# A change to a kernel

A Trainium2 kernel in raw Bass. Each change is traced through the code before it is run; then its result is given, and at the end why.

## The inputs

From the reference program:

~~~python
kernel_name = 'mk_lm_tower_d1_tok_ids512_r4_8cd2f6'
~~~

The reference program's inputs, by name, type and shape:

~~~text
x: int32 [32, 256]
L0_tok_pe: float32 [1250, 128]
L0_attn_W: float32 [128, 384]
L0_attn_b: float32 [384]
L0_ffn_Wg: float32 [128, 8]
L0_ffn_W1: float32 [8, 128, 512]
L0_ffn_b1: float32 [8, 512]
L0_ffn_W2: float32 [8, 512, 128]
L0_ffn_b2: float32 [8, 128]
~~~

## The kernel

This version passes the check below.

~~~python
from contextlib import ExitStack
import numpy as np
import concourse.bass as bass
from concourse import mybir
F32 = mybir.dt.float32
F32R = mybir.dt.float32r
I32 = mybir.dt.int32
ALU = mybir.AluOpType
ACT = mybir.ActivationFunctionType
AX_X = mybir.AxisListType.X
P = 128
D = 128
SEQ = 256
BLK = 512
TILES = BLK // P
SEQS = BLK // SEQ
EXPERTS = 8
CHUNKS = 32
TOPK = 2
GAMMA = 0.984375
EPS = 1e-5
LAG = 4
ZBUFS = 4
SCORE_W = 3 * P
POOL_AT = {"rstd1": 1, "rstd2": 18, "exp": 24, "ids": 9, "gather": (10, 11, 12, 13)}
DVE_AT = {"stats1": 0, "moments1": 1, "norm1": 3, "xa_lo": 5, "out": 9, "v": 10, "att0": 12, "att1": 13,
          "att2": 14, "h_mid": 16, "stats2": 17, "moments2": 18, "norm2": 20, "x_lo": 22, "top": 24, "gate": 26}
ACT_AT = {"yT": 3, "xa_hi": 4, "q": 7, "k": 8, "x_hi": 21}
PE_AT = {"xaT": 5, "q": 7, "k": 8, "yT": 9, "v": 10, "scores0": 11, "scores1": 12, "attended": 16, "xT": 22,
         "logits": 24}
ROW_B1, ROW_BQKV, ROW_B2 = 0, CHUNKS, CHUNKS + 3
ROWS = ROW_B2 + EXPERTS
def attention_factors():
    chunk = np.arange(P) // 2
    gap = chunk[None, :] - chunk[:, None]
    diag = np.where(gap > 0, GAMMA ** (2.0 * np.maximum(gap, 0)), 0.0)
    off = GAMMA ** (2.0 * (gap + P // 2))
    between = np.concatenate([diag, off, diag], axis=1)
    norm = [np.sqrt(sum(GAMMA ** k for k in range(i + 1))) for i in range(3)]
    within = np.zeros((P, P))
    for s in range(P):
        for c in range(2):
            t = 2 * (s // 2) + c
            if t >= s:
                within[s, t] = GAMMA ** (t - s) / norm[1 + s % 2] / np.sqrt(float(D))
    return between.astype(np.float32), within.astype(np.float32)
def build(nc, tok, pe, w_qkv, b_qkv, w_gate, w1, b1, w2, b2, between_d, within_d, ident_d, out, gate_d):
    blocks = tok.shape[0] * tok.shape[1] // BLK
    tok_v = tok.rearrange("b (t p) -> p (b t)", p=P)
    out_v = out.rearrange("b (t p) d -> p (b t) d", p=P)
    ctx = ExitStack()
    with ctx:
        ctx.enter_context(nc.allow_non_contiguous_dma(reason="token ids and gate weights: 4-byte elements"))
        def sb(name, shape, dt=F32):
            return ctx.enter_context(nc.sbuf_tensor(name, shape, dt))
        def sem(name):
            return ctx.enter_context(nc.semaphore(name))
        w1_raw = sb("w1_raw", [P, CHUNKS, P])
        w1_hi = sb("w1_hi", [P, CHUNKS, P], F32R)
        w1_lo = sb("w1_lo", [P, CHUNKS, P], F32R)
        w2_sb = sb("w2_sb", [P, CHUNKS, D])
        wa_raw = sb("wa_raw", [P, 3 * D + EXPERTS])
        wa_hi = sb("wa_hi", [P, 3 * D + EXPERTS], F32R)
        wa_lo = sb("wa_lo", [P, 3 * D + EXPERTS], F32R)
        between = sb("between", [P, SCORE_W])
        within = sb("within", [P, P])
        ident = sb("ident", [P, P])
        rows = sb("rows", [ROWS, P])
        cols = sb("cols", [P, ROWS])
        b2_sum = sb("b2_sum", [P, 1])
        b2_twice = sb("b2_twice", [P, 1])
        bv = sb("bv", [P, D])
        minus_half = sb("minus_half", [P, TILES])
        eps = sb("eps", [P, TILES])
        euler = sb("euler", [P, TILES, TOPK])
        ids = sb("ids", [P, blocks * TILES], I32)
        ids_now = sb("ids_now", [P, TILES], I32)
        h_tok = sb("h_tok", [P, 2, TILES, D])
        stats = sb("stats", [P, TILES, 6])
        mean_var = sb("mean_var", [P, TILES, 2])
        var_eps = sb("var_eps", [P, TILES])
        rstd = sb("rstd", [P, TILES])
        xn = sb("xn", [P, TILES, D])
        xa_hi = sb("xa_hi", [P, BLK], F32R)
        xa_lo = sb("xa_lo", [P, BLK], F32R)
        qT = sb("qT", [P, BLK])
        kT = sb("kT", [P, BLK])
        v_sb = sb("v_sb", [P, TILES, D])
        att_in = sb("att_in", [P, TILES, P])
        att = sb("att", [P, SEQS, SCORE_W])
        att_sum = sb("att_sum", [P, TILES])
        att_abs = sb("att_abs", [P, TILES])
        att_den = sb("att_den", [P, TILES])
        att_rden = sb("att_rden", [P, TILES])
        h_mid = sb("h_mid", [P, 2, TILES, D])
        x_hi = sb("x_hi", [P, 2, BLK], F32R)
        x_lo = sb("x_lo", [P, 2, BLK], F32R)
        top = sb("top", [P, TILES, 8])
        top_rel = sb("top_rel", [P, TILES, TOPK])
        top_exp = sb("top_exp", [P, TILES, TOPK])
        top_sum = sb("top_sum", [P, TILES])
        top_rsum = sb("top_rsum", [P, TILES])
        gate = sb("gate", [P, TOPK, TILES])
        gate_all = sb("gate_all", [P, 2, TOPK, BLK])
        zs = sb("zs", [P, ZBUFS, TOPK, BLK])
        g = sb("g", [P, ZBUFS, TOPK, BLK])
        s = sb("s", [P, ZBUFS, BLK])
        yT = sb("yT", [P, BLK])
        o = sb("o", [P, TILES, D])
        z = [ctx.enter_context(nc.psum_tensor(f"z{i}", [P, BLK], F32)) for i in range(ZBUFS)]
        acc = [ctx.enter_context(nc.psum_tensor(f"acc{i}", [P, BLK], F32)) for i in range(2)]
        even = ctx.enter_context(nc.psum_tensor("even", [P, BLK], F32))
        odd = ctx.enter_context(nc.psum_tensor("odd", [P, BLK], F32))
        wa_in, w1_in, w2_in, const_in, rows_in = (sem(n) for n in ("wa_in", "w1_in", "w2_in", "const_in", "rows_in"))
        wa_hi_ok, wa_lo_ok, w1_hi_ok, w1_lo_ok = (sem(n) for n in ("wa_hi_ok", "wa_lo_ok", "w1_hi_ok", "w1_lo_ok"))
        cols_psum, cols_ok, b2_ok, b2_twice_ok, pool_consts = (
            sem(n) for n in ("cols_psum", "cols_ok", "b2_ok", "b2_twice_ok", "pool_consts"))
        first_ids_in, ids_in, ids_now_ok, rows_gathered = sem("first_ids_in"), sem("ids_in"), sem("ids_now_ok"), sem("rows_gathered")
        ln = [{n: sem(f"ln{w}_{n}") for n in ("stats", "moments", "var_eps", "rstd", "normed")} for w in (1, 2)]
        xaT_psum, xa_hi_ok, xa_lo_ok = sem("xaT_psum"), sem("xa_hi_ok"), sem("xa_lo_ok")
        q_psum, q_ok, k_psum, k_ok, v_psum, v_ok = (
            sem(n) for n in ("q_psum", "q_ok", "k_psum", "k_ok", "v_psum", "v_ok"))
        scores, att_in_ok, att_abs_ok, att_den_ok, att_rden_ok, att_between, att_ok = (
            sem(n) for n in ("scores", "att_in_ok", "att_abs_ok", "att_den_ok", "att_rden_ok", "att_between", "att_ok"))
        attended, h_mid_ok = sem("attended"), sem("h_mid_ok")
        xT_psum, x_hi_ok, x_lo_ok = sem("xT_psum"), sem("x_hi_ok"), sem("x_lo_ok")
        logits, top_ok, top_rel_ok, top_exp_ok, top_sum_ok, top_rsum_ok, gate_ok = (
            sem(n) for n in ("logits", "top_ok", "top_rel_ok", "top_exp_ok", "top_sum_ok", "top_rsum_ok", "gate_ok"))
        gate_out, gate_in = sem("gate_out"), sem("gate_in")
        z_ok, zs_ok, g_ok, s_ok = sem("z_ok"), sem("zs_ok"), sem("g_ok"), sem("s_ok")
        mixed, yT_ok, y_psum, o_ok, stored = (sem(n) for n in ("mixed", "yT_ok", "y_psum", "o_ok", "stored"))
        def run_blocks(body_of):
            eng, body = body_of
            body(0, 0)
            body(1, 1)
            with eng.Fori(1, blocks // 2 - 1) as j:
                body(j * 2, 0)
                body(j * 2 + 1, 1)
            body(blocks - 2, 0, rows_left=False)
            body(blocks - 1, 1, rows_left=False, front_left=False)
        def first(b, n=1):
            return isinstance(b, int) and b < n
        block = ctx.enter_context(nc.Block())
        @block.sync
        def _(sp):
            def spread_gate(a, par):
                sp.wait_ge(gate_ok, a + 1)
                sp.dma_start(gate_d[par].rearrange("k (t p) -> p k t", p=P), gate[:]).then_inc(gate_out, 16)
                sp.wait_ge(gate_out, a * 16 + 16)
                if not first(a, 2):
                    sp.wait_ge(zs_ok, a * CHUNKS - CHUNKS)
                sp.dma_start(gate_all[:, par], gate_d[par:par + 1].broadcast_to([P, TOPK, BLK])).then_inc(gate_in, 16)
            def store(b):
                sp.wait_ge(o_ok, b + 1)
                sp.dma_start(out_v[:, bass.ds(b * TILES, TILES), :], o[:]).then_inc(stored, 16)
            sp.dma_start(ids[:, 0:TILES], tok_v[:, 0:TILES]).then_inc(first_ids_in, 16)
            sp.dma_start(ident[:], ident_d).then_inc(const_in, 16)
            sp.dma_start(wa_raw[:, 0:3 * D], w_qkv).then_inc(wa_in, 16)
            sp.dma_start(wa_raw[:, 3 * D:], w_gate).then_inc(wa_in, 16)
            sp.dma_start(rows[ROW_BQKV:ROW_B2, :], b_qkv.rearrange("(r d) -> r d", d=P)).then_inc(rows_in, 16)
            sp.dma_start(rows[ROW_B1:ROW_BQKV, :], b1.rearrange("e (c f) -> (e c) f", f=P)).then_inc(rows_in, 16)
            sp.dma_start(rows[ROW_B2:ROWS, :], b2).then_inc(rows_in, 16)
            sp.dma_start(bv[:], b_qkv[2 * D:3 * D].rearrange("(o d) -> o d", o=1).broadcast_to([P, D])
                         ).then_inc(const_in, 16)
            sp.dma_start(between[:], between_d).then_inc(const_in, 16)
            sp.dma_start(within[:], within_d).then_inc(const_in, 16)
            sp.dma_start(w1_raw[:].rearrange("p (e c) f -> p e (c f)", e=EXPERTS),
                         w1.rearrange("e d f -> d e f")).then_inc(w1_in, 16)
            sp.dma_start(ids[:, TILES:], tok_v[:, TILES:]).then_inc(ids_in, 16)
            sp.dma_start(w2_sb[:], w2.rearrange("e (c f) d -> f (e c) d", f=P)).then_inc(w2_in, 16)
            spread_gate(0, 0)
            def body(b, par, rows_left=True, front_left=True):
                if not first(b):
                    store(b - 1)
                if front_left:
                    spread_gate(b + 1, 1 - par)
            run_blocks((sp, body))
            store(blocks - 1)
            sp.wait_ge(stored, 16 * blocks)
        @block.gpsimd
        def _(pool):
            def take_ids(a):
                if not first(a, 2):
                    pool.wait_ge(rows_gathered, a * (16 * TILES))
                pool.tensor_copy(ids_now[:], ids[:, bass.ds(a * TILES, TILES)]).then_inc(ids_now_ok, 1)
            def await_ids(a):
                pool.wait_ge(ids_now_ok, a + 1)
                if not first(a, 2):
                    pool.wait_ge(h_mid_ok, a - 1)
            def gather(a, par, t):
                pool.indirect_dma_start(out=h_tok[:, par, t, :], out_offset=None, in_=pe,
                                        in_offset=bass.IndirectOffsetOnAxis(ap=ids_now[:, t:t + 1], axis=0)
                                        ).then_inc(rows_gathered, 16)
            def rstd_of(w, a):
                pool.wait_ge(ln[w]["moments"], a * TILES + TILES)
                pool.tensor_tensor(var_eps[:], mean_var[:, :, 1], eps[:], ALU.add).then_inc(ln[w]["var_eps"], 1)
                pool.wait_ge(ln[w]["var_eps"], a + 1)
                pool.tensor_tensor(rstd[:], var_eps[:], minus_half[:], ALU.pow).then_inc(ln[w]["rstd"], 1)
            def exps(a):
                pool.wait_ge(top_rel_ok, a + 1)
                pool.tensor_tensor(top_exp[:], euler[:], top_rel[:], ALU.pow).then_inc(top_exp_ok, 1)
            def add(b, c):
                pool.wait_ge(g_ok, b * CHUNKS + (c + 1))
                if not (first(b) and c < ZBUFS):
                    pool.wait_ge(mixed, b * CHUNKS + (c - ZBUFS + 1))
                pool.tensor_tensor(s[:, c % ZBUFS, :], g[:, c % ZBUFS, 0, :], g[:, c % ZBUFS, 1, :],
                                   ALU.add).then_inc(s_ok, 1)
            pool.memset(minus_half[:], -0.5).then_inc(pool_consts, 1)
            pool.memset(eps[:], EPS).then_inc(pool_consts, 1)
            pool.memset(euler[:], float(np.e)).then_inc(pool_consts, 1)
            pool.wait_ge(first_ids_in, 16)
            take_ids(0)
            await_ids(0)
            for t in range(TILES):
                gather(0, 0, t)
            rstd_of(0, 0)
            pool.wait_ge(ids_in, 16)
            pool.wait_ge(rows_gathered, 16 * TILES)
            take_ids(1)
            await_ids(1)
            for t in range(TILES):
                gather(1, 1, t)
            rstd_of(1, 0)
            exps(0)
            def body(b, par, rows_left=True, front_left=True):
                for c in range(CHUNKS):
                    if rows_left and c == POOL_AT["gather"][0]:
                        await_ids(b + 2)
                    add(b, c)
                    if rows_left and c == POOL_AT["ids"]:
                        take_ids(b + 2)
                    if front_left and c == POOL_AT["rstd1"]:
                        rstd_of(0, b + 1)
                    if rows_left and c in POOL_AT["gather"]:
                        gather(b + 2, par, POOL_AT["gather"].index(c))
                    if front_left and c == POOL_AT["rstd2"]:
                        rstd_of(1, b + 1)
                    if front_left and c == POOL_AT["exp"]:
                        exps(b + 1)
            run_blocks((pool, body))
        @block.scalar
        def _(act):
            b1_col, b_col = cols[:, ROW_B1:ROW_BQKV], cols[:, ROW_BQKV:ROW_B2]
            def round_off(dst, src, done):
                act.activation(dst, src, ACT.Copy).then_inc(done, 1)
            def xa_high(a):
                act.wait_ge(xaT_psum, a + 1)
                round_off(xa_hi[:], even[:], xa_hi_ok)
            def project(a, psum, psum_ok, dst, ok, bias):
                act.wait_ge(psum_ok, a + 1)
                act.activation(dst[:], psum[:], ACT.Identity, bias=bias).then_inc(ok, 1)
            def x_high(a, par):
                act.wait_ge(xT_psum, a + 1)
                round_off(x_hi[:, par, :], even[:], x_hi_ok)
            def y_bias(b, par):
                act.wait_ge(mixed, b * CHUNKS + CHUNKS)
                if not first(b):
                    act.wait_ge(y_psum, b)
                act.activation(yT[:], acc[par][:], ACT.Identity, bias=b2_twice[:, 0:1]).then_inc(yT_ok, 1)
            def gelus(b, c):
                act.wait_ge(zs_ok, b * CHUNKS + (c + 1))
                if not (first(b) and c < ZBUFS):
                    act.wait_ge(s_ok, b * CHUNKS + (c - ZBUFS + 1))
                act.activation(g[:, c % ZBUFS], zs[:, c % ZBUFS], ACT.Gelu,
                               bias=b1_col[:, c:c + 1]).then_inc(g_ok, 1)
            act.wait_ge(wa_in, 32)
            round_off(wa_hi[:], wa_raw[:], wa_hi_ok)
            act.wait_ge(cols_psum, 1)
            act.activation(cols[:], odd[:, 0:ROWS], ACT.Copy).then_inc(cols_ok, 1)
            act.wait_ge(cols_ok, 1)
            xa_high(0)
            act.wait_ge(w1_in, 16)
            for e in range(EXPERTS):
                part = slice(e * CHUNKS // EXPERTS, (e + 1) * CHUNKS // EXPERTS)
                round_off(w1_hi[:, part], w1_raw[:, part], w1_hi_ok)
                if e == 0:
                    project(0, odd, q_psum, qT, q_ok, b_col[:, 0:1])
                    project(0, even, k_psum, kT, k_ok, b_col[:, 1:2])
            x_high(0, 0)
            act.wait_ge(b2_twice_ok, 1)
            def body(b, par, rows_left=True, front_left=True):
                for c in range(CHUNKS):
                    gelus(b, c)
                    if c == ACT_AT["yT"] and not first(b):
                        y_bias(b - 1, 1 - par)
                    if not front_left:
                        continue
                    if c == ACT_AT["xa_hi"]:
                        xa_high(b + 1)
                    if c == ACT_AT["q"]:
                        project(b + 1, odd, q_psum, qT, q_ok, b_col[:, 0:1])
                    if c == ACT_AT["k"]:
                        project(b + 1, even, k_psum, kT, k_ok, b_col[:, 1:2])
                    if c == ACT_AT["x_hi"]:
                        x_high(b + 1, 1 - par)
            run_blocks((act, body))
            y_bias(blocks - 1, 1)
        @block.vector
        def _(dve):
            def statistics(w, a, src, ready, count):
                dve.wait_ge(ready, count)
                for t in range(TILES):
                    dve.bn_stats(stats[:, t, :], src[:, t, :]).then_inc(ln[w]["stats"], 1)
            def await_statistics(w, a):
                dve.wait_ge(ln[w]["stats"], a * TILES + TILES)
            def moments(w, a):
                for t in range(TILES):
                    dve.bn_aggr(mean_var[:, t, :], stats[:, t, :]).then_inc(ln[w]["moments"], 1)
            def normalise(w, a, src):
                dve.wait_ge(ln[w]["rstd"], a + 1)
                for t in range(TILES):
                    dve.tensor_scalar(xn[:, t, :], src[:, t, :], mean_var[:, t, 0:1], rstd[:, t:t + 1],
                                      ALU.subtract, ALU.mult).then_inc(ln[w]["normed"], 1)
            def low(dst, psum, hi, hi_ok, count, done):
                dve.wait_ge(hi_ok, count)
                dve.tensor_tensor(dst, psum, hi.bitcast(F32), ALU.subtract).then_inc(done, 1)
            def v_bias(a):
                dve.wait_ge(v_psum, a + 1)
                dve.tensor_tensor(v_sb[:], even[:].rearrange("p (t d) -> p t d", t=TILES),
                                  bv[:].rearrange("p (o d) -> p o d", o=1).broadcast_to([P, TILES, D]), ALU.add
                                  ).then_inc(v_ok, 1)
            def diagonal(n):
                at = (n % 2) * 2 * P
                return slice(at, at + P)
            def att_seq(a, r):
                bank = (odd, even)[r]
                dve.wait_ge(scores, a * SEQS + (r + 1))
                for n in (2 * r, 2 * r + 1):
                    dve.tensor_tensor_reduce(att_in[:, n, :], bank[:, diagonal(n)], within[:], 1.0, 0.0,
                                             ALU.mult, ALU.add, att_sum[:, n:n + 1]).then_inc(att_in_ok, 1)
                dve.tensor_tensor(att[:, r, :], bank[:, 0:SCORE_W], between[:], ALU.mult).then_inc(att_between, 1)
            def att_norm(a):
                dve.wait_ge(att_in_ok, a * TILES + TILES)
                dve.scalar_tensor_tensor(out=att_abs[:], in0=att_sum[:], scalar=-1.0, in1=att_sum[:],
                                         op0=ALU.mult, op1=ALU.max).then_inc(att_abs_ok, 1)
                dve.wait_ge(att_abs_ok, a + 1)
                dve.tensor_scalar(att_den[:], att_abs[:], 1.0, None, ALU.max).then_inc(att_den_ok, 1)
                dve.wait_ge(att_den_ok, a + 1)
                dve.reciprocal(att_rden[:], att_den[:]).then_inc(att_rden_ok, 1)
                dve.wait_ge(att_rden_ok, a + 1)
                for n in range(TILES):
                    here = att[:, n // 2, diagonal(n)]
                    dve.wait_ge(att_between, a * SEQS + (n // 2 + 1))
                    dve.scalar_tensor_tensor(out=here, in0=att_in[:, n, :], scalar=att_rden[:, n:n + 1], in1=here,
                                             op0=ALU.mult, op1=ALU.add).then_inc(att_ok, 1)
            def residual(a, par):
                dve.wait_ge(attended, a + 1)
                dve.tensor_tensor(h_mid[:, par], odd[:].rearrange("p (t d) -> p t d", t=TILES), h_tok[:, par],
                                  ALU.add).then_inc(h_mid_ok, 1)
            def await_logits(a):
                dve.wait_ge(logits, a + 1)
            def top_two(a):
                for t in range(TILES):
                    dve.max(top[:, t, :], odd[:, t * EXPERTS:(t + 1) * EXPERTS]).then_inc(top_ok, 1)
                dve.wait_ge(top_ok, a * TILES + TILES)
                dve.tensor_tensor(top_rel[:], top[:, :, 0:TOPK], top[:, :, 0:1].broadcast_to([P, TILES, TOPK]),
                                  ALU.subtract).then_inc(top_rel_ok, 1)
            def gates(a):
                dve.wait_ge(top_exp_ok, a + 1)
                dve.tensor_tensor(top_sum[:], top_exp[:, :, 0], top_exp[:, :, 1], ALU.add).then_inc(top_sum_ok, 1)
                dve.wait_ge(top_sum_ok, a + 1)
                dve.reciprocal(top_rsum[:], top_sum[:]).then_inc(top_rsum_ok, 1)
                dve.wait_ge(top_rsum_ok, a + 1)
                if not first(a):
                    dve.wait_ge(gate_out, a * 16)
                dve.tensor_tensor(gate[:], top_exp[:].rearrange("p t k -> p k t"),
                                  top_rsum[:].rearrange("p (o t) -> p o t", o=1).broadcast_to([P, TOPK, TILES]),
                                  ALU.mult).then_inc(gate_ok, 1)
            def finish(b, par):
                dve.wait_ge(y_psum, b + 1)
                if not first(b):
                    dve.wait_ge(stored, b * 16)
                dve.tensor_tensor(o[:], odd[:].rearrange("p (t d) -> p t d", t=TILES), h_mid[:, par],
                                  ALU.add).then_inc(o_ok, 1)
            def scale(b, par, c):
                if c == 0:
                    dve.wait_ge(gate_in, b * 16 + 16)
                dve.wait_ge(z_ok, b * CHUNKS + (c + 1))
                if not (first(b) and c < ZBUFS):
                    dve.wait_ge(g_ok, b * CHUNKS + (c - ZBUFS + 1))
                both = z[c % ZBUFS][:].rearrange("p (o n) -> p o n", o=1).broadcast_to([P, TOPK, BLK])
                dve.tensor_tensor(zs[:, c % ZBUFS], both, gate_all[:, par], ALU.mult).then_inc(zs_ok, 1)
            statistics(0, 0, h_tok[:, 0], rows_gathered, 16 * TILES)
            await_statistics(0, 0)
            moments(0, 0)
            normalise(0, 0, h_tok[:, 0])
            low(wa_lo[:], wa_raw[:], wa_hi[:], wa_hi_ok, 1, wa_lo_ok)
            dve.wait_ge(cols_ok, 1)
            dve.reduce_sum(b2_sum[:], cols[:, ROW_B2:ROWS], AX_X).then_inc(b2_ok, 1)
            dve.wait_ge(b2_ok, 1)
            dve.tensor_scalar(b2_twice[:], b2_sum[:], float(TOPK), None, ALU.mult).then_inc(b2_twice_ok, 1)
            low(xa_lo[:], even[:], xa_hi[:], xa_hi_ok, 1, xa_lo_ok)
            dve.wait_ge(const_in, 64)
            def w1_low(e):
                part = slice(e * CHUNKS // EXPERTS, (e + 1) * CHUNKS // EXPERTS)
                low(w1_lo[:, part], w1_raw[:, part], w1_hi[:, part], w1_hi_ok, e + 1, w1_lo_ok)
            v_bias(0)
            att_seq(0, 0)
            att_seq(0, 1)
            att_norm(0)
            for e in range(EXPERTS // 2):
                w1_low(e)
            residual(0, 0)
            statistics(1, 0, h_mid[:, 0], h_mid_ok, 1)
            await_statistics(1, 0)
            moments(1, 0)
            normalise(1, 0, h_mid[:, 0])
            for e in range(EXPERTS // 2, EXPERTS):
                w1_low(e)
            low(x_lo[:, 0], even[:], x_hi[:, 0], x_hi_ok, 1, x_lo_ok)
            await_logits(0)
            top_two(0)
            gates(0)
            def body(b, par, rows_left=True, front_left=True):
                a, nxt = b + 1, 1 - par
                for c in range(CHUNKS):
                    if front_left and c == DVE_AT["moments1"]:
                        await_statistics(0, a)
                    if front_left and c == DVE_AT["moments2"]:
                        await_statistics(1, a)
                    if front_left and c == DVE_AT["top"]:
                        await_logits(a)
                    scale(b, par, c)
                    if c == DVE_AT["out"] and not first(b):
                        finish(b - 1, nxt)
                    if not front_left:
                        continue
                    if c == DVE_AT["stats1"]:
                        statistics(0, a, h_tok[:, nxt], rows_gathered, a * (16 * TILES) + 16 * TILES)
                    if c == DVE_AT["moments1"]:
                        moments(0, a)
                    if c == DVE_AT["norm1"]:
                        normalise(0, a, h_tok[:, nxt])
                    if c == DVE_AT["xa_lo"]:
                        low(xa_lo[:], even[:], xa_hi[:], xa_hi_ok, a + 1, xa_lo_ok)
                    if c == DVE_AT["v"]:
                        v_bias(a)
                    if c == DVE_AT["att0"]:
                        att_seq(a, 0)
                    if c == DVE_AT["att1"]:
                        att_seq(a, 1)
                    if c == DVE_AT["att2"]:
                        att_norm(a)
                    if c == DVE_AT["h_mid"]:
                        residual(a, nxt)
                    if c == DVE_AT["stats2"]:
                        statistics(1, a, h_mid[:, nxt], h_mid_ok, a + 1)
                    if c == DVE_AT["moments2"]:
                        moments(1, a)
                    if c == DVE_AT["norm2"]:
                        normalise(1, a, h_mid[:, nxt])
                    if c == DVE_AT["x_lo"]:
                        low(x_lo[:, nxt], even[:], x_hi[:, nxt], x_hi_ok, a + 1, x_lo_ok)
                    if c == DVE_AT["top"]:
                        top_two(a)
                    if c == DVE_AT["gate"]:
                        gates(a)
            run_blocks((dve, body))
            finish(blocks - 1, 1)
        @block.tensor
        def _(te):
            def passes(psum, w_hi, w_lo, m_hi, m_lo):
                te.matmul(psum, w_hi, m_hi, start=True, stop=False)
                te.matmul(psum, w_hi, m_lo, start=False, stop=False)
                return te.matmul(psum, w_lo, m_hi, start=False, stop=True)
            def turn(a, normed, bank, bank_free, free_count, done):
                if free_count is not None:
                    te.wait_ge(bank_free, free_count)
                te.wait_ge(normed, a * TILES + TILES)
                for t in range(TILES):
                    tr = te.transpose(bank[:, t * P:(t + 1) * P], xn[:, t, :], ident[:])
                tr.then_inc(done, 1)
            def xa_turn(a):
                turn(a, ln[0]["normed"], even, x_lo_ok, None if first(a) else a, xaT_psum)
            def query(a):
                te.wait_ge(xa_lo_ok, a + 1)
                if not first(a):
                    te.wait_ge(top_rel_ok, a)
                passes(odd[:], wa_hi[:, 0:D], wa_lo[:, 0:D], xa_hi[:], xa_lo[:]).then_inc(q_psum, 1)
            def key(a):
                passes(even[:], wa_hi[:, D:2 * D], wa_lo[:, D:2 * D], xa_hi[:], xa_lo[:]).then_inc(k_psum, 1)
            def y_turn(b, bank_read, count):
                te.wait_ge(bank_read, count)
                te.wait_ge(yT_ok, b + 1)
                for t in range(TILES):
                    tr = te.transpose(odd[:, t * P:(t + 1) * P], yT[:, t * P:(t + 1) * P], ident[:])
                tr.then_inc(y_psum, 1)
            def value(a):
                te.wait_ge(k_ok, a + 1)
                for t in range(TILES):
                    tok_t = slice(t * P, (t + 1) * P)
                    mm = passes(even[:, tok_t], xa_hi[:, tok_t], xa_lo[:, tok_t], wa_hi[:, 2 * D:3 * D],
                                wa_lo[:, 2 * D:3 * D])
                mm.then_inc(v_psum, 1)
            def score(a, r):
                if r == 0:
                    te.wait_ge(q_ok, a + 1)
                    te.wait_ge(k_ok, a + 1)
                    if not first(a):
                        te.wait_ge(o_ok, a - 1)
                else:
                    te.wait_ge(v_ok, a + 1)
                bank, at = (odd, even)[r], r * SEQ
                te.matmul(bank[:, 0:2 * P], kT[:, at:at + P], qT[:, at:at + 2 * P], start=True, stop=True)
                te.matmul(bank[:, 2 * P:3 * P], kT[:, at + P:at + 2 * P], qT[:, at + P:at + 2 * P],
                          start=True, stop=True).then_inc(scores, 1)
            def attend(a):
                te.wait_ge(v_ok, a + 1)
                te.wait_ge(att_ok, a * TILES + TILES)
                for r in range(SEQS):
                    at, t0 = r * SEQ, 2 * r
                    te.matmul(odd[:, at:at + P], att[:, r, 0:P], v_sb[:, t0, :], start=True, stop=True)
                    te.matmul(odd[:, at + P:at + 2 * P], att[:, r, P:2 * P], v_sb[:, t0, :], start=True, stop=False)
                    mm = te.matmul(odd[:, at + P:at + 2 * P], att[:, r, 2 * P:3 * P], v_sb[:, t0 + 1, :],
                                   start=False, stop=True)
                mm.then_inc(attended, 1)
            def x_turn(a):
                turn(a, ln[1]["normed"], even, None, None, xT_psum)
            def logit(a, par):
                te.wait_ge(x_lo_ok, a + 1)
                for t in range(TILES):
                    tok_t = slice(t * P, (t + 1) * P)
                    mm = passes(odd[:, t * EXPERTS:(t + 1) * EXPERTS], x_hi[:, par, tok_t], x_lo[:, par, tok_t],
                                wa_hi[:, 3 * D:], wa_lo[:, 3 * D:])
                mm.then_inc(logits, 1)
            def hidden(b, par, c):
                if not (first(b) and c < ZBUFS):
                    te.wait_ge(zs_ok, b * CHUNKS + (c - ZBUFS + 1))
                passes(z[c % ZBUFS][:], w1_hi[:, c, :], w1_lo[:, c, :], x_hi[:, par], x_lo[:, par]).then_inc(z_ok, 1)
            def mix(b, par, c):
                te.wait_ge(s_ok, b * CHUNKS + (c + 1))
                if c == 0 and not first(b, 2):
                    te.wait_ge(yT_ok, b - 1)
                te.matmul(acc[par][:], w2_sb[:, c, :], s[:, c % ZBUFS, :], start=c == 0, stop=c == CHUNKS - 1
                          ).then_inc(mixed, 1)
            te.wait_ge(const_in, 64)
            te.wait_ge(rows_in, 48)
            te.transpose(odd[:, 0:ROWS], rows[:], ident[0:ROWS, 0:ROWS]).then_inc(cols_psum, 1)
            xa_turn(0)
            te.wait_ge(wa_lo_ok, 1)
            te.wait_ge(cols_ok, 1)
            query(0)
            key(0)
            value(0)
            score(0, 0)
            score(0, 1)
            attend(0)
            x_turn(0)
            logit(0, 0)
            te.wait_ge(w1_lo_ok, EXPERTS)
            te.wait_ge(w2_in, 16)
            def body(b, par, rows_left=True, front_left=True):
                a, nxt = b + 1, 1 - par
                for c in range(CHUNKS):
                    hidden(b, par, c)
                    if c >= LAG:
                        mix(b, par, c - LAG)
                    elif not first(b):
                        mix(b - 1, nxt, CHUNKS + c - LAG)
                    if c == PE_AT["yT"] and not first(b):
                        if front_left:
                            y_turn(b - 1, q_ok, a + 1)
                        else:
                            y_turn(b - 1, top_rel_ok, b + 1)
                    if not front_left:
                        continue
                    if c == PE_AT["xaT"]:
                        xa_turn(a)
                    if c == PE_AT["q"]:
                        query(a)
                    if c == PE_AT["k"]:
                        key(a)
                    if c == PE_AT["v"]:
                        value(a)
                    if c == PE_AT["scores0"]:
                        score(a, 0)
                    if c == PE_AT["scores1"]:
                        score(a, 1)
                    if c == PE_AT["attended"]:
                        attend(a)
                    if c == PE_AT["xT"]:
                        x_turn(a)
                    if c == PE_AT["logits"]:
                        logit(a, nxt)
            run_blocks((te, body))
            for c in range(CHUNKS - LAG, CHUNKS):
                mix(blocks - 1, 1, c)
            y_turn(blocks - 1, o_ok, blocks - 1)
_INS = ["x", "L0_tok_pe", "L0_attn_W", "L0_attn_b", "L0_ffn_Wg", "L0_ffn_W1", "L0_ffn_b1", "L0_ffn_W2", "L0_ffn_b2"]
def kernel(**inputs):
    import concourse.bacc as bacc
    from concourse.bass_utils import run_bass_kernel_spmd
    nc = bacc.Bacc("TRN2", target_bir_lowering=False, num_devices=1)
    arrays = {f"in_{n}": np.ascontiguousarray(inputs[n]) for n in _INS}
    between, within = attention_factors()
    arrays.update(const_between=between, const_within=within, const_ident=np.eye(P, dtype=np.float32))
    args = [nc.dram_tensor(n, a.shape, mybir.dt.from_np(a.dtype), kind="ExternalInput").ap() for n, a in arrays.items()]
    shape = (*inputs["x"].shape, D)
    out = nc.dram_tensor("out_h", shape, F32, kind="ExternalOutput").ap()
    gate_d = nc.dram_tensor("gate_by_token", (2, TOPK, BLK), F32, kind="Internal").ap()
    build(nc, *args, out, gate_d)
    r = run_bass_kernel_spmd(nc, [arrays], core_ids=[0])
    return r.results[0]["out_h"]
~~~

## The check

Each version is built for the chip and then run in the instruction-level simulator with its race detector on. The run must end, and the outputs must be finite and agree with the reference within bounds. A version can fail by a data race, a semaphore race, a deadlock, NaN or inf, wrong values, a read of memory that it has not written, or a refusal by the build. The simulator fills memory that was never written with NaN and refuses most reads of bytes that still belong to an earlier tile.

## Change 1, to the kernel above

~~~diff
--- before.py
+++ after.py
@@ -19,15 +19,16 @@
 TOPK = 2
 GAMMA = 0.984375
 EPS = 1e-5
-LAG = 4
+LAG = 6
 ZBUFS = 4
+SBUFS = 8
 SCORE_W = 3 * P
-POOL_AT = {"rstd1": 1, "rstd2": 18, "exp": 24, "ids": 9, "gather": (10, 11, 12, 13)}
-DVE_AT = {"stats1": 0, "moments1": 1, "norm1": 3, "xa_lo": 5, "out": 9, "v": 10, "att0": 12, "att1": 13,
-          "att2": 14, "h_mid": 16, "stats2": 17, "moments2": 18, "norm2": 20, "x_lo": 22, "top": 24, "gate": 26}
-ACT_AT = {"yT": 3, "xa_hi": 4, "q": 7, "k": 8, "x_hi": 21}
-PE_AT = {"xaT": 5, "q": 7, "k": 8, "yT": 9, "v": 10, "scores0": 11, "scores1": 12, "attended": 16, "xT": 22,
-         "logits": 24}
+POOL_AT = {"rstd1": 0, "rstd2": 17, "exp": 23, "ids": 7, "gather": (8, 10, 12, 14)}
+DVE_AT = {"stats1": 0, "moments1": 1, "norm1": 4, "out": 10, "v": 11, "att0": 13, "att1": 14,
+          "att2": 15, "h_mid": 17, "stats2": 18, "moments2": 19, "norm2": 21, "x_lo": 24, "top": 25, "gate": 28}
+ACT_AT = {"yT": 5, "xaT": 6, "q": 8, "k": 9, "x_hi": 23}
+PE_AT = {"xaT": 6, "q": 8, "k": 9, "yT": 10, "v": 11, "scores0": 12, "scores1": 13, "attended": 17, "xT": 23,
+         "logits": 25}
 ROW_B1, ROW_BQKV, ROW_B2 = 0, CHUNKS, CHUNKS + 3
 ROWS = ROW_B2 + EXPERTS
 def attention_factors():
@@ -59,9 +60,7 @@
         w1_hi = sb("w1_hi", [P, CHUNKS, P], F32R)
         w1_lo = sb("w1_lo", [P, CHUNKS, P], F32R)
         w2_sb = sb("w2_sb", [P, CHUNKS, D])
-        wa_raw = sb("wa_raw", [P, 3 * D + EXPERTS])
-        wa_hi = sb("wa_hi", [P, 3 * D + EXPERTS], F32R)
-        wa_lo = sb("wa_lo", [P, 3 * D + EXPERTS], F32R)
+        wa = sb("wa", [P, 3 * D + EXPERTS])
         between = sb("between", [P, SCORE_W])
         within = sb("within", [P, P])
         ident = sb("ident", [P, P])
@@ -71,6 +70,7 @@
         b2_twice = sb("b2_twice", [P, 1])
         bv = sb("bv", [P, D])
         minus_half = sb("minus_half", [P, TILES])
+        warm = sb("warm", [P, TILES])
         eps = sb("eps", [P, TILES])
         euler = sb("euler", [P, TILES, TOPK])
         ids = sb("ids", [P, blocks * TILES], I32)
@@ -81,8 +81,7 @@
         var_eps = sb("var_eps", [P, TILES])
         rstd = sb("rstd", [P, TILES])
         xn = sb("xn", [P, TILES, D])
-        xa_hi = sb("xa_hi", [P, BLK], F32R)
-        xa_lo = sb("xa_lo", [P, BLK], F32R)
+        xaT = sb("xaT", [P, BLK])
         qT = sb("qT", [P, BLK])
         kT = sb("kT", [P, BLK])
         v_sb = sb("v_sb", [P, TILES, D])
@@ -93,6 +92,7 @@
         att_den = sb("att_den", [P, TILES])
         att_rden = sb("att_rden", [P, TILES])
         h_mid = sb("h_mid", [P, 2, TILES, D])
+        xT = sb("xT", [P, BLK])
         x_hi = sb("x_hi", [P, 2, BLK], F32R)
         x_lo = sb("x_lo", [P, 2, BLK], F32R)
         top = sb("top", [P, TILES, 8])
@@ -104,7 +104,7 @@
         gate_all = sb("gate_all", [P, 2, TOPK, BLK])
         zs = sb("zs", [P, ZBUFS, TOPK, BLK])
         g = sb("g", [P, ZBUFS, TOPK, BLK])
-        s = sb("s", [P, ZBUFS, BLK])
+        s = sb("s", [P, SBUFS, BLK])
         yT = sb("yT", [P, BLK])
         o = sb("o", [P, TILES, D])
         z = [ctx.enter_context(nc.psum_tensor(f"z{i}", [P, BLK], F32)) for i in range(ZBUFS)]
@@ -112,18 +112,19 @@
         even = ctx.enter_context(nc.psum_tensor("even", [P, BLK], F32))
         odd = ctx.enter_context(nc.psum_tensor("odd", [P, BLK], F32))
         wa_in, w1_in, w2_in, const_in, rows_in = (sem(n) for n in ("wa_in", "w1_in", "w2_in", "const_in", "rows_in"))
-        wa_hi_ok, wa_lo_ok, w1_hi_ok, w1_lo_ok = (sem(n) for n in ("wa_hi_ok", "wa_lo_ok", "w1_hi_ok", "w1_lo_ok"))
+        w1_hi_ok, w1_lo_ok = sem("w1_hi_ok"), sem("w1_lo_ok")
+        warmed = sem("warmed")
         cols_psum, cols_ok, b2_ok, b2_twice_ok, pool_consts = (
             sem(n) for n in ("cols_psum", "cols_ok", "b2_ok", "b2_twice_ok", "pool_consts"))
         first_ids_in, ids_in, ids_now_ok, rows_gathered = sem("first_ids_in"), sem("ids_in"), sem("ids_now_ok"), sem("rows_gathered")
         ln = [{n: sem(f"ln{w}_{n}") for n in ("stats", "moments", "var_eps", "rstd", "normed")} for w in (1, 2)]
-        xaT_psum, xa_hi_ok, xa_lo_ok = sem("xaT_psum"), sem("xa_hi_ok"), sem("xa_lo_ok")
+        xaT_psum, xaT_ok = sem("xaT_psum"), sem("xaT_ok")
         q_psum, q_ok, k_psum, k_ok, v_psum, v_ok = (
             sem(n) for n in ("q_psum", "q_ok", "k_psum", "k_ok", "v_psum", "v_ok"))
         scores, att_in_ok, att_abs_ok, att_den_ok, att_rden_ok, att_between, att_ok = (
             sem(n) for n in ("scores", "att_in_ok", "att_abs_ok", "att_den_ok", "att_rden_ok", "att_between", "att_ok"))
         attended, h_mid_ok = sem("attended"), sem("h_mid_ok")
-        xT_psum, x_hi_ok, x_lo_ok = sem("xT_psum"), sem("x_hi_ok"), sem("x_lo_ok")
+        xT_psum, xT_ok, x_hi_ok, x_lo_ok = sem("xT_psum"), sem("xT_ok"), sem("x_hi_ok"), sem("x_lo_ok")
         logits, top_ok, top_rel_ok, top_exp_ok, top_sum_ok, top_rsum_ok, gate_ok = (
             sem(n) for n in ("logits", "top_ok", "top_rel_ok", "top_exp_ok", "top_sum_ok", "top_rsum_ok", "gate_ok"))
         gate_out, gate_in = sem("gate_out"), sem("gate_in")
@@ -155,8 +156,8 @@
                 sp.dma_start(out_v[:, bass.ds(b * TILES, TILES), :], o[:]).then_inc(stored, 16)
             sp.dma_start(ids[:, 0:TILES], tok_v[:, 0:TILES]).then_inc(first_ids_in, 16)
             sp.dma_start(ident[:], ident_d).then_inc(const_in, 16)
-            sp.dma_start(wa_raw[:, 0:3 * D], w_qkv).then_inc(wa_in, 16)
-            sp.dma_start(wa_raw[:, 3 * D:], w_gate).then_inc(wa_in, 16)
+            sp.dma_start(wa[:, 0:3 * D], w_qkv).then_inc(wa_in, 16)
+            sp.dma_start(wa[:, 3 * D:], w_gate).then_inc(wa_in, 16)
             sp.dma_start(rows[ROW_BQKV:ROW_B2, :], b_qkv.rearrange("(r d) -> r d", d=P)).then_inc(rows_in, 16)
             sp.dma_start(rows[ROW_B1:ROW_BQKV, :], b1.rearrange("e (c f) -> (e c) f", f=P)).then_inc(rows_in, 16)
             sp.dma_start(rows[ROW_B2:ROWS, :], b2).then_inc(rows_in, 16)
@@ -164,6 +165,7 @@
                          ).then_inc(const_in, 16)
             sp.dma_start(between[:], between_d).then_inc(const_in, 16)
             sp.dma_start(within[:], within_d).then_inc(const_in, 16)
+            sp.wait_ge(rows_gathered, 16 * TILES)
             sp.dma_start(w1_raw[:].rearrange("p (e c) f -> p e (c f)", e=EXPERTS),
                          w1.rearrange("e d f -> d e f")).then_inc(w1_in, 16)
             sp.dma_start(ids[:, TILES:], tok_v[:, TILES:]).then_inc(ids_in, 16)
@@ -201,9 +203,9 @@
                 pool.tensor_tensor(top_exp[:], euler[:], top_rel[:], ALU.pow).then_inc(top_exp_ok, 1)
             def add(b, c):
                 pool.wait_ge(g_ok, b * CHUNKS + (c + 1))
-                if not (first(b) and c < ZBUFS):
-                    pool.wait_ge(mixed, b * CHUNKS + (c - ZBUFS + 1))
-                pool.tensor_tensor(s[:, c % ZBUFS, :], g[:, c % ZBUFS, 0, :], g[:, c % ZBUFS, 1, :],
+                if not (first(b) and c < SBUFS):
+                    pool.wait_ge(mixed, b * CHUNKS + (c - SBUFS + 1))
+                pool.tensor_tensor(s[:, c % SBUFS, :], g[:, c % ZBUFS, 0, :], g[:, c % ZBUFS, 1, :],
                                    ALU.add).then_inc(s_ok, 1)
             pool.memset(minus_half[:], -0.5).then_inc(pool_consts, 1)
             pool.memset(eps[:], EPS).then_inc(pool_consts, 1)
@@ -243,15 +245,16 @@
             b1_col, b_col = cols[:, ROW_B1:ROW_BQKV], cols[:, ROW_BQKV:ROW_B2]
             def round_off(dst, src, done):
                 act.activation(dst, src, ACT.Copy).then_inc(done, 1)
-            def xa_high(a):
+            def xa_copy(a):
                 act.wait_ge(xaT_psum, a + 1)
-                round_off(xa_hi[:], even[:], xa_hi_ok)
+                act.activation(xaT[:], even[:], ACT.Copy).then_inc(xaT_ok, 1)
             def project(a, psum, psum_ok, dst, ok, bias):
                 act.wait_ge(psum_ok, a + 1)
                 act.activation(dst[:], psum[:], ACT.Identity, bias=bias).then_inc(ok, 1)
             def x_high(a, par):
                 act.wait_ge(xT_psum, a + 1)
                 round_off(x_hi[:, par, :], even[:], x_hi_ok)
+                act.activation(xT[:], even[:], ACT.Copy).then_inc(xT_ok, 1)
             def y_bias(b, par):
                 act.wait_ge(mixed, b * CHUNKS + CHUNKS)
                 if not first(b):
@@ -263,12 +266,12 @@
                     act.wait_ge(s_ok, b * CHUNKS + (c - ZBUFS + 1))
                 act.activation(g[:, c % ZBUFS], zs[:, c % ZBUFS], ACT.Gelu,
                                bias=b1_col[:, c:c + 1]).then_inc(g_ok, 1)
-            act.wait_ge(wa_in, 32)
-            round_off(wa_hi[:], wa_raw[:], wa_hi_ok)
+            act.wait_ge(pool_consts, 3)
+            act.activation(warm[:], eps[:], ACT.Gelu).then_inc(warmed, 1)
             act.wait_ge(cols_psum, 1)
             act.activation(cols[:], odd[:, 0:ROWS], ACT.Copy).then_inc(cols_ok, 1)
             act.wait_ge(cols_ok, 1)
-            xa_high(0)
+            xa_copy(0)
             act.wait_ge(w1_in, 16)
             for e in range(EXPERTS):
                 part = slice(e * CHUNKS // EXPERTS, (e + 1) * CHUNKS // EXPERTS)
@@ -285,8 +288,8 @@
                         y_bias(b - 1, 1 - par)
                     if not front_left:
                         continue
-                    if c == ACT_AT["xa_hi"]:
-                        xa_high(b + 1)
+                    if c == ACT_AT["xaT"]:
+                        xa_copy(b + 1)
                     if c == ACT_AT["q"]:
                         project(b + 1, odd, q_psum, qT, q_ok, b_col[:, 0:1])
                     if c == ACT_AT["k"]:
@@ -384,29 +387,25 @@
             await_statistics(0, 0)
             moments(0, 0)
             normalise(0, 0, h_tok[:, 0])
-            low(wa_lo[:], wa_raw[:], wa_hi[:], wa_hi_ok, 1, wa_lo_ok)
             dve.wait_ge(cols_ok, 1)
             dve.reduce_sum(b2_sum[:], cols[:, ROW_B2:ROWS], AX_X).then_inc(b2_ok, 1)
             dve.wait_ge(b2_ok, 1)
             dve.tensor_scalar(b2_twice[:], b2_sum[:], float(TOPK), None, ALU.mult).then_inc(b2_twice_ok, 1)
-            low(xa_lo[:], even[:], xa_hi[:], xa_hi_ok, 1, xa_lo_ok)
             dve.wait_ge(const_in, 64)
             def w1_low(e):
                 part = slice(e * CHUNKS // EXPERTS, (e + 1) * CHUNKS // EXPERTS)
                 low(w1_lo[:, part], w1_raw[:, part], w1_hi[:, part], w1_hi_ok, e + 1, w1_lo_ok)
+            for e in range(EXPERTS):
+                w1_low(e)
             v_bias(0)
             att_seq(0, 0)
             att_seq(0, 1)
             att_norm(0)
-            for e in range(EXPERTS // 2):
-                w1_low(e)
             residual(0, 0)
             statistics(1, 0, h_mid[:, 0], h_mid_ok, 1)
             await_statistics(1, 0)
             moments(1, 0)
             normalise(1, 0, h_mid[:, 0])
-            for e in range(EXPERTS // 2, EXPERTS):
-                w1_low(e)
             low(x_lo[:, 0], even[:], x_hi[:, 0], x_hi_ok, 1, x_lo_ok)
             await_logits(0)
             top_two(0)
@@ -431,8 +430,6 @@
                         moments(0, a)
                     if c == DVE_AT["norm1"]:
                         normalise(0, a, h_tok[:, nxt])
-                    if c == DVE_AT["xa_lo"]:
-                        low(xa_lo[:], even[:], xa_hi[:], xa_hi_ok, a + 1, xa_lo_ok)
                     if c == DVE_AT["v"]:
                         v_bias(a)
                     if c == DVE_AT["att0"]:
@@ -471,14 +468,14 @@
                     tr = te.transpose(bank[:, t * P:(t + 1) * P], xn[:, t, :], ident[:])
                 tr.then_inc(done, 1)
             def xa_turn(a):
-                turn(a, ln[0]["normed"], even, x_lo_ok, None if first(a) else a, xaT_psum)
+                turn(a, ln[0]["normed"], even, xT_ok, None if first(a) else a, xaT_psum)
             def query(a):
-                te.wait_ge(xa_lo_ok, a + 1)
+                te.wait_ge(xaT_ok, a + 1)
                 if not first(a):
                     te.wait_ge(top_rel_ok, a)
-                passes(odd[:], wa_hi[:, 0:D], wa_lo[:, 0:D], xa_hi[:], xa_lo[:]).then_inc(q_psum, 1)
+                te.matmul(odd[:], wa[:, 0:D], xaT[:], start=True, stop=True).then_inc(q_psum, 1)
             def key(a):
-                passes(even[:], wa_hi[:, D:2 * D], wa_lo[:, D:2 * D], xa_hi[:], xa_lo[:]).then_inc(k_psum, 1)
+                te.matmul(even[:], wa[:, D:2 * D], xaT[:], start=True, stop=True).then_inc(k_psum, 1)
             def y_turn(b, bank_read, count):
                 te.wait_ge(bank_read, count)
                 te.wait_ge(yT_ok, b + 1)
@@ -489,8 +486,7 @@
                 te.wait_ge(k_ok, a + 1)
                 for t in range(TILES):
                     tok_t = slice(t * P, (t + 1) * P)
-                    mm = passes(even[:, tok_t], xa_hi[:, tok_t], xa_lo[:, tok_t], wa_hi[:, 2 * D:3 * D],
-                                wa_lo[:, 2 * D:3 * D])
+                    mm = te.matmul(even[:, tok_t], xaT[:, tok_t], wa[:, 2 * D:3 * D], start=True, stop=True)
                 mm.then_inc(v_psum, 1)
             def score(a, r):
                 if r == 0:
@@ -516,12 +512,13 @@
                 mm.then_inc(attended, 1)
             def x_turn(a):
                 turn(a, ln[1]["normed"], even, None, None, xT_psum)
-            def logit(a, par):
-                te.wait_ge(x_lo_ok, a + 1)
+            def logit(a):
+                te.wait_ge(xT_ok, a + 1)
+                te.wait_ge(h_mid_ok, a + 1)
                 for t in range(TILES):
                     tok_t = slice(t * P, (t + 1) * P)
-                    mm = passes(odd[:, t * EXPERTS:(t + 1) * EXPERTS], x_hi[:, par, tok_t], x_lo[:, par, tok_t],
-                                wa_hi[:, 3 * D:], wa_lo[:, 3 * D:])
+                    mm = te.matmul(odd[:, t * EXPERTS:(t + 1) * EXPERTS], xT[:, tok_t], wa[:, 3 * D:],
+                                   start=True, stop=True)
                 mm.then_inc(logits, 1)
             def hidden(b, par, c):
                 if not (first(b) and c < ZBUFS):
@@ -531,13 +528,13 @@
                 te.wait_ge(s_ok, b * CHUNKS + (c + 1))
                 if c == 0 and not first(b, 2):
                     te.wait_ge(yT_ok, b - 1)
-                te.matmul(acc[par][:], w2_sb[:, c, :], s[:, c % ZBUFS, :], start=c == 0, stop=c == CHUNKS - 1
+                te.matmul(acc[par][:], w2_sb[:, c, :], s[:, c % SBUFS, :], start=c == 0, stop=c == CHUNKS - 1
                           ).then_inc(mixed, 1)
             te.wait_ge(const_in, 64)
             te.wait_ge(rows_in, 48)
             te.transpose(odd[:, 0:ROWS], rows[:], ident[0:ROWS, 0:ROWS]).then_inc(cols_psum, 1)
             xa_turn(0)
-            te.wait_ge(wa_lo_ok, 1)
+            te.wait_ge(wa_in, 32)
             te.wait_ge(cols_ok, 1)
             query(0)
             key(0)
@@ -546,12 +543,15 @@
             score(0, 1)
             attend(0)
             x_turn(0)
-            logit(0, 0)
+            logit(0)
+            te.wait_ge(x_lo_ok, 1)
             te.wait_ge(w1_lo_ok, EXPERTS)
             te.wait_ge(w2_in, 16)
             def body(b, par, rows_left=True, front_left=True):
                 a, nxt = b + 1, 1 - par
                 for c in range(CHUNKS):
+                    if c == 0 and not first(b):
+                        te.wait_ge(x_lo_ok, b + 1)
                     hidden(b, par, c)
                     if c >= LAG:
                         mix(b, par, c - LAG)
@@ -581,7 +581,7 @@
                     if c == PE_AT["xT"]:
                         x_turn(a)
                     if c == PE_AT["logits"]:
-                        logit(a, nxt)
+                        logit(a)
             run_blocks((te, body))
             for c in range(CHUNKS - LAG, CHUNKS):
                 mix(blocks - 1, 1, c)
~~~

### Trace

1. The diff, in order.
   - Constants: LAG 4 to 6, new SBUFS = 8, and all four schedules moved.
   - SBUF: `wa_raw/wa_hi/wa_lo` become `wa`; `xa_hi/xa_lo` become `xaT`; `warm` and `xT` are new; `s` has 8 slots.
   - Semaphores: the `wa_*` and `xa_*` ones go; `warmed`, `xaT_ok` and `xT_ok` are new.
   - SP: loads `wa`, and waits `rows_gathered` 64 before the w1 load.
   - Pool: `add` uses the 8-slot ring.
   - ACT: warm Gelu, `xa_copy`, and a second read of `even` in `x_high`.
   - DVE: both `wa`/`xa` low passes removed; all eight `w1_low` calls come before `v_bias(0)`.
   - PE: plain fp32 matmuls for q, k, v and logits; `xa_turn` waits `xT_ok`; `logit` waits `xT_ok` and `h_mid_ok`; `x_lo_ok` is waited at c == 0; `mix` uses 8 slots.

2. Space. Per partition, the `wa` group falls by 3136 bytes, the `xa` pair is replaced by `xaT` and `xT` of equal size, `s` grows by 8192 and `warm` by 16. Four 16 KiB weight tensors, 16 KiB each for `zs`, `g` and `s`, and about 52 KB of others give roughly 167 KB plus ids. The Trainium skill's SBUF page gives about 208 KiB usable. PSUM still has eight banks. Nothing overflows.

3. New names. `wa` is written by two DMAs raising `wa_in` to 32, and PE has `te.wait_ge(wa_in, 32)` before `query(0)`. `eps` is ready after `act.wait_ge(pool_consts, 3)`, where exactly three memsets increment. `warm` is never read. `xaT` is read after `xaT_ok` a+1 and `xT` after `xT_ok` a+1. The operands are fp32 with matching shapes: `xT[:, tok_t]` [128,128] against `wa[:, 3 * D:]` [128,8].

4. Can the new SP wait deadlock? The first ids load is issued before it. Pool gathers four rows tiles from `pe` without needing w1 or `ids_in`, so the count reaches 64. The next gathers need `ids_in`, issued after SP's wait, so no other increment can meet that wait.

5. Prologue cycle, since DVE now needs `w1_hi_ok` 8 before `v_bias(0)`. ACT does part 0, then q and k. `query(0)` needs `xaT_ok` 1, `wa_in` and `cols_ok`; `key(0)` follows. DVE has normalised already. ACT finishes parts 1 to 7, DVE proceeds, and `value(0)` needs only `k_ok`. The chain completes.

6. The s ring. `add(c)` writes slot c % 8 after `mixed` >= 32b + c - 7. For b=0, c=8 that is 1, meaning mix 0 finished with slot 0. For b=1, c=0 it is 25, meaning mix 24 finished, again slot 0. At b=1, c=31 it is 56, releasing chunk 23. PE issues mix c-8 in step c-2, whose hidden needs only `zs_ok` of c-5. The g slots stay guarded by `s_ok` at distance four. The tail runs mix 26..31.

7. Steady-state holds, body b. `y_bias(b-1)` at ACT c=5 needs `mixed` 32b, produced by PE at c=5 with LAG 6, since that step issues chunk 31. xaT sits at PE 6 and ACT 6, q at 8/8, k at 9/9. `y_turn` at 10 needs `q_ok` and `yT_ok`, and DVE `finish` is at 10. `score(a,0)` at 12 needs `o_ok` = b. Scores 12/13 feed DVE 13/14, att 15 feeds PE 17, residual is DVE 17, moments DVE 19. Pool waits for those after add 17; DVE scale(19) needs `g_ok` 16, already reachable. Norm2 at 21 feeds PE 23, ACT 23 and DVE 24.

8. Logits. DVE waits before scale(25), while PE's logit 25 follows hidden 25, needing zs 22. Pool stops after add 23 until top_rel; PE's mix 19 needs only s 20. Gates at 28 need `top_exp_ok`, and scale(28) needs `g_ok` 25, whose gelu needs s 21. The last body skips the front work and takes `top_rel_ok` b+1. No cycle appears.

9. Pool ids and gathers. Ids at 7 wait `rows_gathered` for all earlier gathers; `await_ids` at 8 precedes the first gather. `h_mid_ok` b+1 means `residual(b)` has read `h_tok[par]`. Gathers end at c=14 and the next body's DVE c=0 waits the full count.

10. Does PE overwrite `even` while DVE still reads it for x_lo? For the bank, `xa_turn(a)` waits `xT_ok` a. In body b=a-1, however, `te.wait_ge(x_lo_ok, b + 1)` at c=0 stands before it; for b=0 the prologue waits 1. The same wait covers `hidden`'s read of `x_lo[par]`. Middle trip b=2: the wait is 3, after `low` for blocks 0, 1 and 2. Closed.

11. Single-buffered `xT` and `xaT`. ACT writes `xT` for a after `xT_psum` a+1; `x_turn(a)` follows `logit(a-1)` on PE. The Trainium skill's TensorE page says matmuls complete in program order, so those reads are over. `xaT` has the same cover through `xa_turn`. `x_hi[nxt]` is written after `x_turn`, behind `hidden(b-1, nxt, 31)`.

12. The `odd` bank. `logit` overwrites what `residual` reads; `h_mid_ok` a+1 orders it. `query` waits `top_rel_ok` a. `key` overwrites `even` after `xaT_ok`, its only reader now. `x_turn` comes behind `attend`, whose `att_ok` follows both DVE score reads.

13. `x_high` increments `x_hi_ok` after its first copy, then starts `act.activation(xT[:], even[:], ...)`. DVE is released by `x_hi_ok` and reads `even` too. Are these two reads ordered? No line orders them. They overlap in the same bank and partitions. No byte is written then, so neither value depends on their order as memory accesses. The Trainium skill's PSUM page does warn that ACT and DVE reads of one bank × quadrant collide on silicon, even read with read. The check is a simulator with a race detector, and whether it counts two reads as a conflict is not shown by the printed lines.

14. Values. fp32 q, k, v and logit products replace three split passes, at no less precision. The FFN still uses hi/lo with unchanged formulas. Gelu of 1e-5 is finite.

15. Weighing. Every write-against-read pair closes, no wait cycle or ring error is found, and space suffices. The riskiest new access is the xT copy from `even` beside DVE's x_lo read; the later overwrite of `even` is closed against DVE's read by `te.wait_ge(x_lo_ok, b + 1)`. The read-with-read overlap remains as the one exposure, to a bank-conflict report. The forecast is a pass, with that conflict as the chief alternative.

Verdict before the run: it passes the check (chance of passing: 62 in 100).

### Result

The version failed with a data race.

~~~text
PsumBankConflict: PSUM bank conflict (core 0): DVE READ(even) and the earlier Activation READ(even) both use PSUM bank 6, partitions 0-31, and nothing orders them: the earlier instruction is Activation instruction #15 and engine DVE is only synchronized with Activation instructions through #14.
Prior Instruction I-1103 : ACT Activation out=[dt.float32@xT_set:[[512, 128], [1, 512]]] in=[dt.float32@even_set:[[512, 128], [1, 512]], 0, 1, 0] func=ActivationFunctionType.Copy  update:S[xT_ok]++1
Current Instruction I-1985 : DVE TensorTensor wait:S[x_hi_ok]>=1 out=[dt.float32r@x_lo_set:[[1024, 128], [1, 512]]] in=[dt.float32@even_set:[[512, 128], [1, 512]], dt.float32@x_hi_set:[[1024, 128], [1, 512]]] op=AluOpType.subtract  update:S[x_lo_ok]++1
~~~

## Trying a fix

Step 13 already found this fault. The message's Activation #15 (I-1103) is the `xT` copy, while DVE's I-1985 is `low` for `x_lo`, released by `x_hi_ok` >= 1 from #14. DVE's wait must cover both ACT reads of bank 6; raising `x_hi_ok` last does that for the prologue and every body.

~~~diff
--- before.py
+++ after.py
@@ -254,6 +254,6 @@
             def x_high(a, par):
                 act.wait_ge(xT_psum, a + 1)
+                act.activation(xT[:], even[:], ACT.Copy).then_inc(xT_ok, 1)
                 round_off(x_hi[:, par, :], even[:], x_hi_ok)
-                act.activation(xT[:], even[:], ACT.Copy).then_inc(xT_ok, 1)
             def y_bias(b, par):
                 act.wait_ge(mixed, b * CHUNKS + CHUNKS)
~~~

After the swap `x_hi_ok` comes from the later ACT read, so DVE starts after both. The new risk is that `xT_ok` no longer covers the last ACT read of `even`. PE's `x_lo_ok` wait before `xa_turn` does, since `low` waited for `x_hi_ok`; `logit` writes only `odd`. No wait, count or space changes, so no deadlock is added. A second fault hidden in the moved schedules is the remaining risk. Chance of passing: 86 in 100.

The patched version passed the check.

The passing run confirms that the swap orders the two bank 6 reads for the check; it was not run on a chip. It cures the fault. DVE's `x_lo` pass gives up its overlap with the `xT` copy, and the `x_hi` copy now comes after the `xT` copy. Every part of the change stays. "every body" in the cause is too wide: the last body has `front_left=False` and never reaches `x_high`. No other place needs mending.

## Why change 1 failed

The rule comes from the Trainium skill's PSUM page: two engines must not access one bank and quadrant at the same time, two reads included. Before the change `x_high` read `even` once, so the `x_hi_ok` wait in `low` covered all of ACT's reads there.

On a chip the overlap would do harm. The skill's trn2 measurements for ScalarE read with VectorE read in one bank and quadrant give `PSUM_COLLISION` and mostly wrong data. This kernel's overlap on a chip was not run.

The trace in hindsight. Step 13 left open whether the check counts two reads. The stated check names a race detector and fails a data race. With the skill's read-with-read rule, that made a failure the likelier outcome, although the printed lines did not settle it. The step's remark that neither value depends on the order as memory accesses does not carry over to a chip, where colliding readers mostly get wrong data.

Step 10's overwrite guard holds, in the patched version too: `xT_ok` now comes before ACT's last read of `even`, and the `x_lo_ok` wait at c == 0 covers that read. It does not order the two reads against each other. Step 15 ranked a proven unordered pair below a pass.

Step 1 says that the `wa_*` semaphores go. Only `wa_hi_ok` and `wa_lo_ok` do; `wa_in` stays, as step 3 uses it.

The numbers of step 2 (3136 is 4704 less 1568) and of step 7 (32 + 5 - 6 = 31) hold.

To carry over. When a change adds a second read of a PSUM bank after the increment that releases another engine, check that the new read and the other engine's accesses of the same bank and quadrant are ordered, in either direction, because two reads there conflict too. Here that means that DVE waits for ACT's last read.
